# A change to a kernel

A Trainium2 kernel in raw Bass. Each change is traced through the code before it is run; then its result is given, and at the end why.

## The inputs

From the reference program:

~~~python
kernel_name = 'mk_conv_preact_d1_conv_nchw256_r2_ec796a'
_drawn_inputs = setup_inputs
def setup_inputs(seed: int=0):
    np.random.seed(seed)
    _w = jnp.asarray
    def _rec_inputs():
        import jax
        import jax.numpy as jnp
        _gk = jax.random.key(seed)
        x = -0.0002928 + 1 * jax.random.normal(jax.random.fold_in(_gk, 1), (4, 128, 32, 32), jnp.float32)
        return x
    x = _rec_inputs()
    def _L0_conv_setup():
        import jax, jax.numpy as jnp
        import numpy as np
        THRESHOLD = 10.0
        K = 24
        EPS = 1e-09
        BN_EPS = 1e-05
        key = jax.random.key(seed)
        k0, k1, k2, k3 = jax.random.split(key, 4)
        B, C, H, W = (4, 128, 32, 32)
        x = jax.random.normal(k0, (B, C, H, W), jnp.float32)
        fc_w = jax.random.normal(k1, (C, C), jnp.float32) * (1.0 / np.sqrt(C))
        fc_b = jax.random.normal(k2, (C,), jnp.float32) * 0.01
        dist_w = jax.random.normal(k3, (32, C), jnp.float32) * (1.0 / np.sqrt(C))
        bn_gamma = jnp.ones((C,), jnp.float32)
        bn_beta = jnp.zeros((C,), jnp.float32)
        return {'x': x, 'fc_w': fc_w, 'fc_b': fc_b, 'dist_w': dist_w, 'bn_gamma': bn_gamma, 'bn_beta': bn_beta}
    _L0_conv_all = _L0_conv_setup()
    _L0_conv_in = {k: v for k, v in _L0_conv_all.items() if k in ('fc_w', 'fc_b', 'dist_w', 'bn_gamma', 'bn_beta')}
    del _L0_conv_all
    return {'x': x, 'L0_conv_fc_w': _L0_conv_in['fc_w'], 'L0_conv_fc_b': _L0_conv_in['fc_b'], 'L0_conv_dist_w': _L0_conv_in['dist_w'], 'L0_conv_bn_gamma': _L0_conv_in['bn_gamma'], 'L0_conv_bn_beta': _L0_conv_in['bn_beta']}
def setup_inputs(seed=0):
    import zlib
    import numpy as np
    out = dict(_drawn_inputs(seed))
    spreads = {'L0_conv_bn_gamma': (1.0, 0.2), 'L0_conv_bn_beta': (0.0, 0.1)}
    factors = {}
    for name, (base, spread) in spreads.items():
        noise = np.random.default_rng([zlib.crc32(name.encode()), seed]).standard_normal(out[name].shape)
        drawn = base * np.exp(spread * noise) if base else spread * noise
        out[name] = jnp.asarray(drawn.astype(out[name].dtype))
    for name, factor in factors.items():
        out[name] = (out[name] * factor).astype(out[name].dtype)
    return out
~~~

## The kernel

This version passes the check below. Parts that the changes do not touch are left out, as marked.

~~~python
from contextlib import ExitStack
import concourse.bass as bass
from concourse import mybir
from concourse.alu_op_type import AluOpType as ALU
import numpy as np
ACT = mybir.ActivationFunctionType
AX = mybir.AxisListType
F32 = mybir.dt.float32
BF16 = mybir.dt.bfloat16
I32 = mybir.dt.int32
F32R = mybir.dt.float32r
P = 128
B, C, N, E = 4, 128, 1024, 32
TILES = N // P
ALL = B * TILES
HALF = N // 2
TH = TILES // 2
PIECES = 3
NEAREST = 24
CHUNK = 64
CHUNKS = N // CHUNK
GROUP = 4
GN_EPS, BN_EPS, DEG_EPS = 1e-5, 1e-5, 1e-9
assert GN_EPS == BN_EPS
KEYS = 8
HS = TILES
SIGNS = 3
THRS = 4
FLAGS = 4
XBUFS = 3
LAG = 3
AHEAD = 4
SCALE_STEP = {1: LAG, 2: LAG, 3: LAG - 1}
EMB_STEPS = {0: 1, 5: 2, 10: 3}
X_MIDDLE = {1: (0, 1), 4: (1, 0), 5: (1, 1), 9: (2, 0), 10: (2, 1), 19: (3, 0), 24: (3, 1)}
X_LOW = {2: (0, 1), 5: (1, 0), 6: (1, 1), 10: (2, 0), 11: (2, 1), 23: (3, 0), 25: (3, 1)}
X_STEPS = {3: [(1, 0)], 4: [(1, 1)], 8: [(2, 0)], 9: [(2, 1)], 18: [(3, 0), (3, 1)]}
T_BLOCKS = HALF // (C + 1)
T_BANKS = -(-TILES // T_BLOCKS)
ROWS = E + 2
SECOND = P // 2
LAST_IN = -float(np.nextafter(np.float32(100), np.float32(200))) / 2
FIRST_OUT = -float(np.nextafter(np.float32(-2 * LAST_IN), np.float32(200))) / 2
FULL = N - 2 * NEAREST
UNDER_BITS = int(np.float32(P - 0.5).view(np.int32))
KEY_SCALE = float(np.nextafter(np.float32(1), np.float32(0)))
SELF_NOISE = 2.0 ** -11
SELF_MOST = 49.0
LOWEST = -3.0e38
HIGHEST = -1.0e-20
C_GROUP, C_IDENT, C_SQ, C_LR = 0, P, 2 * P, 3 * P
C_END = C_LR + 4
def constants():
    c = np.zeros((P, C_END), np.float32)
    c[:, C_GROUP:C_GROUP + P] = np.kron(np.eye(P // GROUP), np.full((GROUP, GROUP), 1.0 / GROUP))
    c[:, C_IDENT:C_IDENT + P] = np.eye(P)
    for row in (0, SECOND):
        for copy in (0, SECOND):
            c[row:row + E, C_SQ + copy + E:C_SQ + copy + E + 2] = -0.5
        c[row:row + E, C_LR] = c[row:row + E, C_LR + 2] = 1.0
        c[row + E, C_LR + 1] = c[row + E + 1, C_LR] = 1.0
        c[row + E, C_LR + 2] = c[row + E + 1, C_LR + 3] = 1.0
    return c
def halves():
    return [(h, slice(h * HALF, (h + 1) * HALF)) for h in range(2)]
def build(nc, x, fc_wT, fc_b, dist_wide, gamma, beta, const, norm_rows, inv_rows, out):
    ctx = ExitStack()
    with ctx:
        def sb(name, shape, dt=F32):
            return ctx.enter_context(nc.sbuf_tensor(name, shape, dt))
        def ps(name, shape, dt=F32):
            return ctx.enter_context(nc.psum_tensor(name, shape, dt))
        def sem(name):
            return ctx.enter_context(nc.semaphore(name))
# ... lines 75 to 77 left out
        cst = sb("cst", [P, C_END])
# ... lines 79 to 81 left out
        bias = sb("bias", [P, 1])
# ... lines 83 to 96 left out
        left = sb("left", [P, 2, N])
        right = sb("right", [P, 2, HALF])
# ... lines 99 to 104 left out
        key = sb("key", [P, KEYS, N])
# ... lines 106 to 113 left out
        H = sb("H", [P, HS, N], BF16)
        HT = sb("HT", [P, 2, TILES, N], BF16)
        cs = sb("cs", [P, B, TILES])
        picked = sb("picked", [P, 1])
        rdv = sb("rdv", [P, B, TILES])
        rdvp = sb("rdvp", [P, 2, TILES], F32R)
        rde = sb("rde", [P, TILES])
        t32 = sb("t32", [P, N])
        tr32 = sb("tr32", [P, N])
        tp = sb("tp", [P, 2, PIECES, N], BF16)
# ... lines 124 to 129 left out
        pg = ps("pg", [P, 2, HALF])
        pt = ps("pt", [P, T_BANKS, HALF])
        po = ps("po", [P, 2, HALF])
        misc = ps("misc", [P, HALF])
        names = ("const_in d_in w_in x_in0 x_in1 x_in23 out_done setup ones_cols gstat gmean gdm gvar gsd gscale "
                 "xn0_ready xn_ready filled drained po_filled po_drained e_sq n_filled l_made r_made norm_out norm_in "
                 "x_hi x_res x_mid "
                 "x_lo limited signed lowered flagged flag_read clipped noise_made key_used h_ready h_used t_scaled t_hi t_res "
                 "t_mid t_lo rdv_ready rdv_out dvb_in spread dvb_made o_ready o_used y_ready step slow_step stats_done bn_sd "
                 "bn_affine silu_done summed filler_set").split()
        s = {n: sem("s_" + n) for n in names}
        ht_in = [sem(f"s_ht_in{t}") for t in range(TILES)]
        def x_cols(b, t, q, wide=C):
            at = q * C + (q > 0)
            return xp[:, b % XBUFS, t, at:at + wide]
        T_GROUPS = [[(0, 3), (3, 1)], [(4, 2), (6, 2)]]
        def flag_at(k):
            row = k % FLAGS * (P // FLAGS)
            return misc[row:row + 1, 0:1]
        def least_at(k):
            row = k % FLAGS * (P // FLAGS)
            return least[row:row + 1, 0:1]
        g_sums = [misc, misc, pt[:, 0, :]]
        block = ctx.enter_context(nc.Block())
        first_pairs = [("key", 0, t) for t in range(AHEAD)]
        def pairs_of_step(b, t):
            got = []
            k = b * TILES + t + AHEAD
            if k < ALL:
                got.append(("key", k // TILES, k % TILES))
            if (B - 1, 0) in X_STEPS.get(b * TILES + t, []):
                got.append(("x", B - 1, 0))
            return got
        pair = {f: p for p, f in enumerate(first_pairs + [f for b in range(B) for t in range(TILES)
                                                           for f in pairs_of_step(b, t)])}
        po_pair = {("emb", 0): 0, ("x", 0): 1, ("emb", 1): 2, ("x", 1): 3, ("emb", 2): 4, ("x", 2): 5, ("emb", 3): 6}
        def x_bank(b, h):
            return (po if ("x", b) in po_pair else pg)[:, h, :]
        GATHER = {}
        for b in range(1, B):
            first = SCALE_STEP[b] + (1 if b == B - 1 else 2)
# ... lines 171 to 175 left out
        RELEASE = {k: [k - LAG] if k >= LAG else [] for k in range(ALL)}
# ... lines 177 to 179 left out
        def parts(b):
            return [(0, HALF), (HALF, 3 * HALF // 2), (3 * HALF // 2, N)] if b == B - 1 else [(0, HALF), (HALF, N)]
        def out_bank(b, i):
            a, z = parts(b)[i]
            return (pt if b == B - 1 else po)[:, i, 0:z - a]
        SILUS = [(b, a, z) for b in range(B) for a, z in ([(0, HALF), (HALF, N)] if b == 0 else
                                                          parts(b) if b == B - 1 else [(0, N)])]
        SUMS = [(b, a, z) for b in range(B) for a, z in parts(b)]
        def silus_before(b, z):
            return 1 + [sb == b and sa < z <= sz for sb, sa, sz in SILUS].index(True)
        @block.sync
        def _(sp):
            sp.dma_start(x_sb[:, 0, 0:HALF], x[0, :, 0:HALF]).then_inc(s["x_in0"], 16)
            sp.dma_start(cst[:, :], const).then_inc(s["const_in"], 16)
            sp.wait_ge(s["x_in0"], 32)
            sp.dma_start(x_sb[:, 1, :], x[1]).then_inc(s["x_in1"], 16)
            sp.dma_start(x_sb[:, 2:B, :], x[2:B].rearrange("b c n -> c b n")).then_inc(s["x_in23"], 16)
            def norms_out(b):
                sp.wait_ge(s["r_made"], b + 1)
                sp.dma_start(norm_rows[b, :].rearrange("(h n) -> h n", h=2),
                             right[E:SECOND + E + 1:SECOND, b % 2, :]).then_inc(s["norm_out"], 16)
            def norms_in(b):
                sp.wait_ge(s["norm_out"], 16 * (b + 1))
                sp.dma_start(nsq[:, b, :], norm_rows[b, :].rearrange("(t p) -> p t", p=P),
                             allow_slow_non_contiguous=True).then_inc(s["norm_in"], 16)
            def inverse_out(b):
                sp.wait_ge(s["rdv_ready"], b + 1)
                sp.dma_start(inv_rows[b, :].rearrange("(t p) -> p t", p=P), rdv[:, b, :],
                             allow_slow_non_contiguous=True).then_inc(s["rdv_out"], 16)
            def inverse_in(b):
                if b > 1:
                    sp.wait_ge(s["o_used"], 2 * (b - 1))
                sp.wait_ge(s["rdv_out"], 16 * (b + 1))
                sp.dma_start(dvb[:, b % 2, :], inv_rows[b:b + 1, :].to_broadcast([P, N])).then_inc(s["dvb_in"], 16)
            def transpose(b, t):
                k = b * TILES + t
                if t == 0 and b > 1:
                    sp.wait_ge(s["o_ready"], 2 * (b - 1))
                sp.wait_ge(s["h_ready"], k + 1)
                sp.dma_start_transpose(HT[:, b % 2, :, t * P:(t + 1) * P], H[:, k % HS, :])\
                    .then_inc(ht_in[t], 16)
            norms_out(0)
            norms_in(0)
            norms_out(1)
            norms_in(1)
            for b in range(B):
                for t in range(TILES):
                    transpose(b, t)
                    if b > 0 and t == 0:
                        inverse_in(b - 1)
                    for step, image in EMB_STEPS.items():
                        if image > 1 and b * TILES + t == step + 2 - LAG:
                            norms_out(image)
                        if image > 1 and b * TILES + t == step + 3 - LAG:
                            norms_in(image)
                    if t == TILES - 1 and b < B - 1:
                        inverse_out(b)
            for i, (b, a, z) in enumerate(SUMS):
                sp.wait_ge(s["summed"], i + 1)
                sp.dma_start(out[b, :, a:z], y[:, b, a:z]).then_inc(s["out_done"], 16)
            sp.wait_ge(s["out_done"], 16 * len(SUMS))
        @block.tensor
        def _(pe):
            group = cst[:, C_GROUP:C_GROUP + P]
            sqsum = cst[:, C_SQ:C_SQ + P]
            def group_means(k, a, z):
                pe.wait_ge(s["gstat"], k + 1)
                pe.matmul(g_sums[k][:, 0:z - a], group, gn_mv[:, a:z, 0], start=True, stop=True).then_inc(s["gmean"], 1)
            def group_variances(k, a, z):
                pe.wait_ge(s["gdm"], k + 1)
                pe.matmul(g_sums[k][:, B:B + z - a], group, gn_q[:, a:z], start=True, stop=True).then_inc(s["gvar"], 1)
            def bank_free(p, h):
                if p > 0:
                    pe.wait_ge(s["drained"], 2 * (p - 1) + h + 1)
            def po_free(item, h):
                if po_pair[item] > 0:
                    pe.wait_ge(s["po_drained"], 2 * (po_pair[item] - 1) + h + 1)
            def embed(b):
                pe.wait_ge(s["d_in"], 16)
                if b > 0:
                    pe.wait_ge(s["xn_ready"], b)
                else:
                    pe.wait_ge(s["xn0_ready"], 2)
                for h in range(2):
                    po_free(("emb", b), h)
                    for row, half in ((0, h), (SECOND, 1 - h)):
                        rows = slice(row, row + SECOND)
                        mm = pe.matmul(po[rows, h, :], dW[:, rows], xn[:, b, half * HALF:(half + 1) * HALF], start=True,
                                       stop=False, skip_group_check=True)
                    mm.then_inc(s["po_filled"], 1)
            def norms(b):
                pe.wait_ge(s["e_sq"], b + 1)
                for h in range(2):
                    for row, half in ((0, h), (SECOND, 1 - h)):
                        rows = slice(row, row + SECOND)
                        src = slice(half * SECOND, half * SECOND + E)
                        mm = pe.matmul(po[rows, h, :], sqsum[src, rows], esq[src, :], start=False, stop=True,
                                       skip_group_check=True)
                    mm.then_inc(s["n_filled"], 1)
            def fill_x(b, h):
                if b == 0:
                    pe.wait_ge(s["w_in"], 16 * 4)
                if ("x", b) in po_pair:
                    po_free(("x", b), h)
                else:
                    bank_free(pair["x", b, 0], h)
                for i in range(TH):
                    n = h * HALF + i * P
                    mm = pe.matmul(x_bank(b, h)[:, i * C:(i + 1) * C], xn[:, b, n:n + P], wT[:, :], start=True, stop=True,
                                   skip_group_check=True)
                mm.then_inc(s["po_filled" if ("x", b) in po_pair else "filled"], 1)
            def fill_key(b, t):
                p = pair["key", b, t]
                if t == 0:
                    pe.wait_ge(s["r_made"], b + 1)
                    pe.wait_ge(s["l_made"], 2 * b + 2)
                for h in range(2):
                    bank_free(p, h)
                    rows = slice(h * SECOND, (h + 1) * SECOND)
                    at = (t * P + h * HALF) % N
                    pe.matmul(pg[:, h, :], left[rows, b % 2, at:at + P], right[rows, b % 2, :],
                              start=True, stop=True).then_inc(s["filled"], 1)
            def flag(k):
                pe.wait_ge(s["lowered"], k + 1)
                if k >= FLAGS:
                    pe.wait_ge(s["flag_read"], k - FLAGS + 1)
                pe.matmul(flag_at(k), low[:, k % THRS:k % THRS + 1], one[:, :], start=True,
                          stop=True).then_inc(s["flagged"], 1)
            def scatter(k):
                b, t = divmod(k, TILES)
                if t == 0:
                    pe.wait_ge(s["x_lo"], 2 * (b + 1))
                    if b == 0:
                        pe.wait_ge(s["ones_cols"], 1)
                        pe.wait_ge(s["gsd"], 3)
                    if b > 0:
                        pe.wait_ge(s["t_scaled"], 2 * b)
                pe.wait_ge(s["h_ready"], k + 1)
                for j in range(TILES):
                    lhs = H[:, k % HS, j * P:(j + 1) * P]
                    at = j % T_BLOCKS * (C + 1)
                    for q in range(PIECES):
                        wide = C + 1 if q == 0 else C
                        mm = pe.matmul(pt[:, j // T_BLOCKS, at:at + wide], lhs, x_cols(b, t, q, wide),
                                       start=(t == 0 and j % T_BLOCKS == 0 and q == 0),
                                       stop=(t == TILES - 1 and q == PIECES - 1), skip_group_check=True)
                mm.then_inc(s["h_used"], 1)
            gathered = [0] * B
            def gather_order(b):
                n = len(parts(b))
                if b == B - 1:
                    return [(part, q) for part in range(n) for q in range(PIECES)]
                return [(part, q) for q in range(PIECES) for part in range(n)]
            def gather(b, n):
                for i in range(gathered[b], gathered[b] + n):
# ... lines 335 to 339 left out
                    if q == 0 and j == 0 and b == 0:
                        pe.wait_ge(s["po_drained"], 2 * po_pair["emb", B - 1] + part + 1)
                    if q == 0 and j == 0 and 0 < b < B - 1:
                        pe.wait_ge(s["o_used"], 2 * (b - 1) + part + 1)
# ... lines 344 to 348 left out
                    if q == PIECES - 1 and j == TILES - 1:
                        mm.then_inc(s["o_ready"], 1)
                gathered[b] += n
            def spread_inverse(b):
                pe.wait_ge(s["rdv_ready"], b + 1)
                pe.wait_ge(s["setup"], 3)
                for h in range(2):
                    pe.wait_ge(s["drained"], 2 * (len(pair) - 1) + h + 1)
                    for i in range(TH):
                        t = h * TH + i
                        for q in range(2):
                            mm = pe.matmul(pg[:, h, i * P:(i + 1) * P], rdvp[:, q, t:t + 1].to_broadcast([P, P]),
                                           ident_r[:, :], start=(q == 0), stop=(q == 1), skip_group_check=True)
                    mm.then_inc(s["spread"], 1)
            def keep_busy(n):
                for i in range(n):
                    pe.matmul(pt[:, 1, :], filler[:, 0:P], filler[:, :], start=True, stop=True,
                              skip_group_check=True)
            pe.wait_ge(s["filler_set"], 2)
            keep_busy(12)
            pe.wait_ge(s["const_in"], 16)
            group_means(0, 0, 1)
            keep_busy(2)
# ... lines 372 to 378 left out
            group_variances(1, 1, 2)
            fill_key(0, 1)
            fill_key(0, 2)
            for h in range(2):
                fill_x(0, h)
            fill_key(0, 3)
            group_means(2, 2, B)
            keep_busy(3)
            for b in range(B):
                for t in range(TILES):
                    k = b * TILES + t
                    settled = RELEASE[k - 1] if k > 0 else []
                    if b > 0 and t == SCALE_STEP[b]:
                        for kk in settled:
                            scatter(kk)
                    if k + AHEAD < ALL:
                        fill_key((k + AHEAD) // TILES, (k + AHEAD) % TILES)
                    early = k >= ALL - 3
                    if early:
# ... lines 398 to 404 left out
                        norms(EMB_STEPS[k - 1])
                    for bb, h in X_STEPS.get(k, []):
                        fill_x(bb, h)
                    if k > 0 and not early:
                        flag(k - 1)
                    if k == 1:
                        group_variances(2, 2, B)
# ... lines 412 to 421 left out
        def _(act):
            act.dma_start(x_sb[:, 0, HALF:N], x[0, :, HALF:N]).then_inc(s["x_in0"], 16)
            act.dma_start(dW[:, :], dist_wide).then_inc(s["d_in"], 16)
            act.dma_start(wT[:, :], fc_wT).then_inc(s["w_in"], 16)
            act.dma_start(bias[:, :], fc_b).then_inc(s["w_in"], 16)
            act.dma_start(gb[:, 0:1], gamma).then_inc(s["w_in"], 16)
            act.dma_start(gb[:, 1:2], beta).then_inc(s["w_in"], 16)
            act.wait_ge(s["setup"], 1)
            act.activation(warm[:, :], eps_col[:, :], ACT.Sqrt)
            def group_sd(k, a, z):
                act.wait_ge(s["gvar"], k + 1)
                act.activation(gn_sd[:, a:z], g_sums[k][:, B:B + z - a], ACT.Sqrt, bias=eps_col[:, :]).then_inc(s["gsd"], 1)
            def squares(b):
                act.wait_ge(s["po_filled"], 2 * po_pair["emb", b] + 1)
                act.activation(esq[:, :], po[:, 0, :], ACT.Square).then_inc(s["e_sq"], 1)
            def copy_left(b, h):
                act.wait_ge(s["n_filled"], 2 * b + h + 1)
                act.activation(left[:, b % 2, h * HALF:(h + 1) * HALF], po[:, h, :], ACT.Identity,
                               scale=cst[:, C_LR:C_LR + 1], bias=cst[:, C_LR + 1:C_LR + 2]).then_inc(s["l_made"], 1)
            def copy_right(b):
                if b > 1:
                    act.wait_ge(s["norm_out"], 16 * (b - 1))
                act.activation(right[:, b % 2, :], po[:, 0, :], ACT.Identity, scale=cst[:, C_LR + 2:C_LR + 3],
                               bias=cst[:, C_LR + 3:C_LR + 4]).then_inc(s["r_made"], 1)
            def operands(b, h):
                copy_left(b, h)
                if h == 0:
                    copy_right(b)
                    act.wait_ge(s["r_made"], b + 1)
                act.wait_ge(s["l_made"], 2 * b + h + 1)
                act.sem_inc(s["po_drained"], 1)
            def first_operands():
                copy_left(0, 1)
                act.wait_ge(s["r_made"], 1)
                copy_left(0, 0)
                act.wait_ge(s["l_made"], 2)
                for h in range(2):
                    act.sem_inc(s["po_drained"], 1)
            def drain_x(b, h):
                cols = slice(h * HALF, (h + 1) * HALF)
                if ("x", b) in po_pair:
                    act.wait_ge(s["po_filled"], 2 * po_pair["x", b] + h + 1)
                else:
                    act.wait_ge(s["filled"], 2 * pair["x", b, 0] + h + 1)
                if b > 0:
                    act.wait_ge(s["x_lo"], 2 * (b - 1) + h + 1)
                if b >= XBUFS:
                    act.wait_ge(s["h_used"], TILES * (b - XBUFS + 1))
                act.activation(x32[:, cols], x_bank(b, h), ACT.Copy).then_inc(s["x_hi"], 1)
                act.wait_ge(s["x_hi"], 4 * b + 2 * h + 1)
                act.sem_inc(s["po_drained" if ("x", b) in po_pair else "drained"], 1)
                act.activation(x_cols(b, slice(h * TH, (h + 1) * TH), 0),
                               x32[:, cols].rearrange("p (t c) -> p t c", c=C), ACT.Copy).then_inc(s["x_hi"], 1)
            def drain_key(b, t):
                p = pair["key", b, t]
                k = b * TILES + t
                for h, cols in halves():
                    act.wait_ge(s["filled"], 2 * p + h + 1)
                    if h == 0 and k >= KEYS:
                        act.wait_ge(s["key_used"], k - KEYS + 1)
                    act.activation(key[:, k % KEYS, cols], pg[:, h, :], ACT.Copy).then_inc(s["drained"], 1)
            def mark(k):
                b, t = divmod(k, TILES)
                act.wait_ge(s["limited"], k + 1)
                if k >= SIGNS:
                    act.wait_ge(s["clipped"], k - SIGNS + 1)
                act.activation(sign[:, k % SIGNS, :], key[:, k % KEYS, :], ACT.Sign, scale=-KEY_SCALE,
                               bias=thr[:, k % THRS:k % THRS + 1], accum_out=cs[:, b, t:t + 1]).then_inc(s["signed"], 1)
            def t_high(b):
                for h, cols in halves():
                    act.wait_ge(s["t_scaled"], 2 * b + h + 1)
                    if h == 0 and b > 1:
                        act.wait_ge(s["o_ready"], 2 * (b - 1))
                    act.activation(tp[:, b % 2, 0, cols], t32[:, cols], ACT.Copy).then_inc(s["t_hi"], 1)
            def t_middle(b):
                for h, cols in halves():
                    act.wait_ge(s["t_res"], 2 * b + h + 1)
                    act.activation(tp[:, b % 2, 1, cols], tr32[:, cols], ACT.Copy).then_inc(s["t_mid"], 1)
            def spread_copy(b):
                for h, cols in halves():
                    act.wait_ge(s["spread"], h + 1)
                    act.activation(dvb[:, b % 2, cols], pg[:, h, :], ACT.Copy).then_inc(s["dvb_made"], 1)
            group_sd(0, 0, 1)
            squares(0)
            first_operands()
            drain_key(0, 0)
            group_sd(1, 1, 2)
            drain_key(0, 1)
            drain_key(0, 2)
            for h in range(2):
                drain_x(0, h)
            drain_key(0, 3)
            for b in range(B):
                for t in range(TILES):
                    k = b * TILES + t
                    if k > 0:
                        mark(k - 1)
                    if k == 2:
                        group_sd(2, 2, B)
                    if k - 2 in EMB_STEPS:
                        operands(EMB_STEPS[k - 2], 1)
# ... lines 523 to 538 left out
            act.wait_ge(s["stats_done"], 1)
            act.activation(bn_s[:, 0:1], bn_mv[:, 1:2], ACT.Sqrt, bias=eps_col[:, :]).then_inc(s["bn_sd"], 1)
            act.wait_ge(s["bn_affine"], 2)
            for b, a, z in SILUS:
                act.activation(y[:, b, a:z], y[:, b, a:z], ACT.Silu, scale=bn_s[:, 2:3],
                               bias=bn_s[:, 3:4]).then_inc(s["silu_done"], 1)
        @block.gpsimd
        def _(pool):
            pool.memset(filler[:, :].bitcast(F32), 1.0).then_inc(s["filler_set"], 1)
            pool.memset(one[:, :], 1.0).then_inc(s["filler_set"], 1)
            pool.memset(eps_col[:, :], GN_EPS).then_inc(s["setup"], 1)
            def normalise(b):
                pool.tensor_scalar(xn[:, b, :], x_sb[:, b, :], gn_nm[:, b:b + 1], gn_rs[:, b:b + 1],
                                   ALU.add, ALU.mult).then_inc(s["xn_ready"], 1)
            def x_tiles(a, h):
                return a[:, h * HALF:(h + 1) * HALF].rearrange("p (t c) -> p t c", c=C)
            def x_piece(b, h, q):
                return x_cols(b, slice(h * TH, (h + 1) * TH), q)
            def x_middle(b, h):
                pool.wait_ge(s["x_hi"], 4 * b + 2 * h + 2)
                pool.tensor_tensor(x_tiles(xr32, h), x_tiles(x32, h), x_piece(b, h, 0), ALU.subtract)\
                    .then_inc(s["x_res"], 1)
                pool.wait_ge(s["x_res"], 2 * b + h + 1)
                pool.tensor_copy(x_piece(b, h, 1), x_tiles(xr32, h)).then_inc(s["x_mid"], 1)
            def x_low(b, h):
                pool.wait_ge(s["x_mid"], 2 * b + h + 1)
                pool.tensor_tensor(x_piece(b, h, 2), x_tiles(xr32, h), x_piece(b, h, 1), ALU.subtract)\
                    .then_inc(s["x_lo"], 1)
            def t_residual(b):
                for h, cols in halves():
                    pool.wait_ge(s["t_hi"], 2 * b + h + 1)
                    pool.tensor_tensor(tr32[:, cols], t32[:, cols], tp[:, b % 2, 0, cols], ALU.subtract)\
                        .then_inc(s["t_res"], 1)
            def t_low(b):
                for h, cols in halves():
                    pool.wait_ge(s["t_mid"], 2 * b + h + 1)
                    pool.tensor_tensor(tp[:, b % 2, 2, cols], tr32[:, cols], tp[:, b % 2, 1, cols], ALU.subtract)\
                        .then_inc(s["t_lo"], 1)
            def residual(b, h):
                pool.wait_ge(s["o_used"], 2 * b + h + 1)
                pool.tensor_tensor(y[:, b, h * HALF:(h + 1) * HALF], prod[:, h, :], xn[:, b, h * HALF:(h + 1) * HALF],
                                   ALU.add).then_inc(s["y_ready"], 1)
            def adjacency(k):
                b, t = divmod(k, TILES)
                pool.wait_ge(s["signed"], k + 1)
                if k >= THRS:
                    pool.wait_ge(s["flagged"], k - THRS + 1)
                pool.tensor_scalar(low[:, k % THRS:k % THRS + 1], cs[:, b, t:t + 1], float(FULL), None, ALU.is_ge)\
                    .then_inc(s["lowered"], 1)
                if k >= HS:
                    pool.wait_ge(s["h_used"], k - HS + 1)
                    pool.wait_ge(ht_in[k % HS], 16 * (k // HS))
                pool.tensor_scalar(H[:, k % HS, :], sign[:, k % SIGNS, :], -1.0, -0.5, ALU.add, ALU.mult)\
                    .then_inc(s["clipped"], 1)
            def self_noise(b):
                pool.wait_ge(s["norm_in"], 16 * (b + 1))
                if b > 0:
                    pool.wait_ge(s["noise_made"], 3 * b)
                pool.tensor_scalar(vast[:, :], nsq[:, b, :], -SELF_MOST / SELF_NOISE, LOWEST, ALU.is_lt, ALU.mult)\
                    .then_inc(s["noise_made"], 1)
                pool.tensor_scalar(noise[:, b, :], nsq[:, b, :], SELF_NOISE, HIGHEST, ALU.mult, ALU.min)\
                    .then_inc(s["noise_made"], 1)
                pool.wait_ge(s["noise_made"], 3 * b + 2)
                pool.tensor_tensor(noise[:, b, :], noise[:, b, :], vast[:, :], ALU.add).then_inc(s["noise_made"], 1)
            self_noise(0)
            pool.wait_ge(s["gscale"], 2)
            pool.wait_ge(s["x_in1"], 16)
            normalise(1)
            x_middle(0, 0)
            x_low(0, 0)
            pool.wait_ge(s["const_in"], 16)
            pool.tensor_copy(ident_b[:, :], cst[:, C_IDENT:C_IDENT + P]).then_inc(s["setup"], 1)
            pool.tensor_copy(ident_r[:, :], cst[:, C_IDENT:C_IDENT + P]).then_inc(s["setup"], 1)
            for b in range(B):
                for t in range(TILES):
# ... lines 614 to 620 left out
                    if k == 4:
                        pool.wait_ge(s["gscale"], 3)
                        pool.wait_ge(s["x_in23"], 16)
                        normalise(2)
                    if k == 7:
                        normalise(3)
                    if t == TILES - 2 and b + 1 < B:
                        self_noise(b + 1)
                    if b > 0 and t == SCALE_STEP[b] + 1:
                        t_residual(b - 1)
# ... lines 631 to 640 left out
        def _(dve):
            chain = [0]
            def signal(ins):
                chain[0] += 1
                ins.then_inc(s["step"], 1)
                return chain[0]
            def link(ins):
                dve.wait_ge(s["step"], signal(ins))
            def group_stats(a, z):
                for b in range(a, z):
                    for h in range(2):
                        ins = dve.bn_stats(gn_stats[:, b, h, :], x_sb[:, b, h * HALF:(h + 1) * HALF])
                return signal(ins)
            def group_moments(a, z):
                for b in range(a, z):
                    ins = dve.bn_aggr(gn_mv[:, b, :], gn_stats[:, b, :, :])
                ins.then_inc(s["gstat"], 1)
            def group_scale(k, a, z):
                dve.wait_ge(s["gmean"], k + 1)
                moved = signal(dve.tensor_tensor(gn_dm[:, a:z], gn_mv[:, a:z, 0], g_sums[k][:, 0:z - a], ALU.subtract))
                signal(dve.tensor_scalar(gn_nm[:, a:z], g_sums[k][:, 0:z - a], -1.0, None, ALU.mult))
                dve.wait_ge(s["step"], moved)
                for b in range(a, z):
                    ins = dve.scalar_tensor_tensor(gn_q[:, b:b + 1], gn_dm[:, b:b + 1], gn_dm[:, b:b + 1],
                                                   gn_mv[:, b:b + 1, 1], ALU.mult, ALU.add)
                ins.then_inc(s["gdm"], 1)
            def group_inverse(k, a, z):
                dve.wait_ge(s["gsd"], k + 1)
                dve.reciprocal(gn_rs[:, a:z], gn_sd[:, a:z]).then_inc(s["gscale"], 1)
            def candidates(k, chunks):
                if 0 in chunks:
                    dve.wait_ge(s["drained"], 2 * pair["key", k // TILES, k % TILES] + (1 if k == 0 else 2))
                for c in chunks:
                    if k == 0 and c == CHUNKS // 2:
                        dve.wait_ge(s["drained"], 2 * pair["key", 0, 0] + 2)
                    ins = dve.max(cand[:, k % 2, c, :], key[:, k % KEYS, c * CHUNK:(c + 1) * CHUNK])
                if CHUNKS - 1 in chunks:
                    signal(ins)
            def limit(k):
                b, t = divmod(k, TILES)
                def ahead(first, end):
                    if k + 1 < ALL:
                        candidates(k + 1, range(first, end))
# ... lines 684 to 707 left out
            def read_flag(k):
                dve.wait_ge(s["flagged"], k + 1)
                dve.tensor_copy(least_at(k), flag_at(k)).then_inc(s["flag_read"], 1)
            def release(k):
                dve.wait_ge(s["flag_read"], k + 1)
                dve.wait_ge(s["clipped"], k + 1)
                under = dve.value_load(least_at(k).bitcast(I32))
                with dve.If(under < UNDER_BITS):
                    pick(k)
                with dve.Else():
                    dve.nop()
                dve.sem_inc(s["h_ready"], 1)
                dve.sem_inc(s["key_used"], 1)
# ... lines 721 to 724 left out
                def then(ins):
                    steps[0] += 1
                    ins.then_inc(s["slow_step"], 1)
                    dve.wait_ge(s["slow_step"], steps[0])
# ... lines 729 to 740 left out
            def scale_t(b):
# ... lines 742 to 744 left out
                full = TILES // T_BLOCKS
                for js, banks, n in ((slice(0, full * T_BLOCKS), slice(0, full), T_BLOCKS),
                                     (slice(full * T_BLOCKS, TILES), slice(full, T_BANKS), TILES - full * T_BLOCKS)):
                    cols = pt[:, banks, C:n * (C + 1):C + 1]
                    ins = dve.tensor_scalar(rde[:, js].rearrange("p (a n) -> p a n", n=n), cols, DEG_EPS, None, ALU.max)
                link(ins)
                link(dve.reciprocal(rde[:, :], rde[:, :]))
                for h, groups in enumerate(T_GROUPS):
                    for j, n in groups:
                        blocks = pt[:, j // T_BLOCKS, j % T_BLOCKS * (C + 1):(j % T_BLOCKS + n) * (C + 1)]
                        ins = dve.tensor_tensor(t32[:, j * C:(j + n) * C].rearrange("p (j c) -> p j c", c=C),
# ... lines 756 to 758 left out
            def split_last_t(b):
                for h, cols in halves():
                    dve.wait_ge(s["t_hi"], 2 * b + h + 1)
                    dve.tensor_tensor(tr32[:, cols], t32[:, cols], tp[:, b % 2, 0, cols], ALU.subtract)\
                        .then_inc(s["t_res"], 1)
                for h, cols in halves():
                    dve.wait_ge(s["t_mid"], 2 * b + h + 1)
                    dve.tensor_tensor(tp[:, b % 2, 2, cols], tr32[:, cols], tp[:, b % 2, 1, cols], ALU.subtract)\
                        .then_inc(s["t_lo"], 1)
            def invert_dv(b):
                link(dve.tensor_scalar(rdv[:, b, :], cs[:, b, :], -0.5, N / 2, ALU.mult, ALU.add))
                link(dve.tensor_scalar(rdv[:, b, :], rdv[:, b, :], DEG_EPS, None, ALU.max))
                if b < B - 1:
                    dve.reciprocal(rdv[:, b, :], rdv[:, b, :]).then_inc(s["rdv_ready"], 1)
                else:
                    link(dve.reciprocal(rdv[:, b, :], rdv[:, b, :]))
                    link(dve.tensor_copy(rdvp[:, 0, :], rdv[:, b, :]))
                    dve.tensor_tensor(rdvp[:, 1, :], rdv[:, b, :], rdvp[:, 0, :].bitcast(F32), ALU.subtract)\
                        .then_inc(s["rdv_ready"], 1)
            def out_part(b, i):
                a, z = parts(b)[i]
                dve.wait_ge(s["o_ready"], 2 * b + i + 1)
                if b > 0:
                    dve.wait_ge(s["y_ready"], 2 * (b - 1) + a // HALF + 1)
                if b < B - 1:
                    dve.wait_ge(s["dvb_in"], 16 * (b + 1))
                else:
                    dve.wait_ge(s["dvb_made"], a // HALF + 1)
                dve.tensor_tensor(prod[:, a // HALF, a % HALF:a % HALF + z - a],
                                  out_bank(b, i), dvb[:, b % 2, a:z], ALU.mult)\
                    .then_inc(s["o_used"], 1)
            def y_stats(b, h):
                dve.wait_ge(s["y_ready"], 2 * b + h + 1)
                return dve.bn_stats(bn_st[:, 2 * b + h, :], y[:, b, h * HALF:(h + 1) * HALF])
            dve.memset(xp[:, :, :, C:C + 1], 1.0).then_inc(s["ones_cols"], 1)
            dve.wait_ge(s["x_in0"], 32)
            dve.wait_ge(s["step"], group_stats(0, 1))
# ... lines 796 to 864 left out
def kernel(x, L0_conv_fc_w, L0_conv_fc_b, L0_conv_dist_w, L0_conv_bn_gamma, L0_conv_bn_beta):
# ... lines 866 to 880 left out
    args = [nc.dram_tensor(k, a.shape, mybir.dt.from_np(a.dtype), kind="ExternalInput").ap()
            for k, a in arrays.items()]
    out = nc.dram_tensor("out", (B, C, N), F32, kind="ExternalOutput").ap()
    norm_rows = nc.dram_tensor("norm_rows", (B, N), F32, kind="Internal").ap()
    inv_rows = nc.dram_tensor("inv_rows", (B, N), F32, kind="Internal").ap()
# ... lines 886 to 889 left out
~~~

## The check

Each version is built for the chip and then run in the instruction-level simulator with its race detector on. The run must end, and the outputs must be finite and agree with the reference within bounds. A version can fail by a data race, a semaphore race, a deadlock, NaN or inf, wrong values, a read of memory that it has not written, or a refusal by the build. The simulator fills memory that was never written with NaN and refuses most reads of bytes that still belong to an earlier tile.

## Change 1, to the kernel above

~~~diff
--- before.py
+++ after.py
@@ -31,10 +31,10 @@
 LAG = 3
 AHEAD = 4
 SCALE_STEP = {1: LAG, 2: LAG, 3: LAG - 1}
-EMB_STEPS = {0: 1, 5: 2, 10: 3}
-X_MIDDLE = {1: (0, 1), 4: (1, 0), 5: (1, 1), 9: (2, 0), 10: (2, 1), 19: (3, 0), 24: (3, 1)}
-X_LOW = {2: (0, 1), 5: (1, 0), 6: (1, 1), 10: (2, 0), 11: (2, 1), 23: (3, 0), 25: (3, 1)}
-X_STEPS = {3: [(1, 0)], 4: [(1, 1)], 8: [(2, 0)], 9: [(2, 1)], 18: [(3, 0), (3, 1)]}
+EMB_STEPS = {0: 1, 6: 2, 11: 3}
+X_MIDDLE = {2: (0, 0), 3: (0, 1), 5: (1, 0), 6: (1, 1), 10: (2, 0), 11: (2, 1), 19: (3, 0), 24: (3, 1)}
+X_LOW = {2: (0, 0), 3: (0, 1), 5: (1, 0), 6: (1, 1), 11: (2, 0), 12: (2, 1), 23: (3, 0), 25: (3, 1)}
+X_STEPS = {4: [(1, 0)], 5: [(1, 1)], 9: [(2, 0)], 10: [(2, 1)], 18: [(3, 0), (3, 1)]}
 T_BLOCKS = HALF // (C + 1)
 T_BANKS = -(-TILES // T_BLOCKS)
 ROWS = E + 2
@@ -117,6 +117,7 @@
         picked = sb("picked", [P, 1])
         rdv = sb("rdv", [P, B, TILES])
         rdvp = sb("rdvp", [P, 2, TILES], F32R)
+        inv = sb("inv", [TILES, P])
         rde = sb("rde", [P, TILES])
         t32 = sb("t32", [P, N])
         tr32 = sb("tr32", [P, N])
@@ -131,8 +132,8 @@
         pt = ps("pt", [P, T_BANKS, HALF])
         po = ps("po", [P, 2, HALF])
         misc = ps("misc", [P, HALF])
-        names = ("const_in d_in w_in x_in0 x_in1 x_in23 out_done setup ones_cols gstat gmean gdm gvar gsd gscale "
-                 "xn0_ready xn_ready filled drained po_filled po_drained e_sq n_filled l_made r_made norm_out norm_in "
+        names = ("const_in d_in w_in x_in0 x_in1 x0_filled x_in23 out_done setup ones_cols gstat gmean gdm gvar gsd gscale "
+                 "xn0_ready xn_ready filled drained po_filled po_drained e_sq n_filled l_made r_made norm_out norm_in r_in r_clear turned rows_made "
                  "x_hi x_res x_mid "
                  "x_lo limited signed lowered flagged flag_read clipped noise_made key_used h_ready h_used t_scaled t_hi t_res "
                  "t_mid t_lo rdv_ready rdv_out dvb_in spread dvb_made o_ready o_used y_ready step slow_step stats_done bn_sd "
@@ -149,6 +150,7 @@
         def least_at(k):
             row = k % FLAGS * (P // FLAGS)
             return least[row:row + 1, 0:1]
+        turned = pt[0:TILES, T_BANKS - 1, HALF - P:HALF]
         g_sums = [misc, misc, pt[:, 0, :]]
         block = ctx.enter_context(nc.Block())
         first_pairs = [("key", 0, t) for t in range(AHEAD)]
@@ -162,9 +164,9 @@
             return got
         pair = {f: p for p, f in enumerate(first_pairs + [f for b in range(B) for t in range(TILES)
                                                            for f in pairs_of_step(b, t)])}
-        po_pair = {("emb", 0): 0, ("x", 0): 1, ("emb", 1): 2, ("x", 1): 3, ("emb", 2): 4, ("x", 2): 5, ("emb", 3): 6}
+        po_pair = {("emb", 0): 0, ("emb", 1): 1, ("x", 1): 2, ("emb", 2): 3, ("x", 2): 4, ("emb", 3): 5}
         def x_bank(b, h):
-            return (po if ("x", b) in po_pair else pg)[:, h, :]
+            return pt[:, T_BANKS - 1, :] if b == 0 else (po if ("x", b) in po_pair else pg)[:, h, :]
         GATHER = {}
         for b in range(1, B):
             first = SCALE_STEP[b] + (1 if b == B - 1 else 2)
@@ -194,18 +196,29 @@
             sp.wait_ge(s["x_in0"], 32)
             sp.dma_start(x_sb[:, 1, :], x[1]).then_inc(s["x_in1"], 16)
             sp.dma_start(x_sb[:, 2:B, :], x[2:B].rearrange("b c n -> c b n")).then_inc(s["x_in23"], 16)
+            def right_in(b):
+                sp.wait_ge(s["l_made"], 2 * b + 1)
+                sp.wait_ge(s["r_clear"], 1)
+                if b > 1:
+                    sp.wait_ge(s["filled"], 2 * pair["key", b - 2, TILES - 1] + 2)
+                    sp.wait_ge(s["r_in"], 64 * (b - 1))
+                for row in (0, SECOND):
+                    sp.dma_start(right[row:row + E, b % 2, :], left[row:row + E, b % 2, 0:HALF]).then_inc(s["r_in"], 16)
+                for to, src in ((E, E + 1), (E + 1, E)):
+                    sp.dma_start(right[to:SECOND + to + 1:SECOND, b % 2, :],
+                                 left[src:SECOND + src + 1:SECOND, b % 2, 0:HALF]).then_inc(s["r_in"], 16)
             def norms_out(b):
-                sp.wait_ge(s["r_made"], b + 1)
+                if b == 0:
+                    sp.wait_ge(s["l_made"], 2)
                 sp.dma_start(norm_rows[b, :].rearrange("(h n) -> h n", h=2),
-                             right[E:SECOND + E + 1:SECOND, b % 2, :]).then_inc(s["norm_out"], 16)
+                             left[E + 1:SECOND + E + 2:SECOND, b % 2, 0:HALF]).then_inc(s["norm_out"], 16)
             def norms_in(b):
                 sp.wait_ge(s["norm_out"], 16 * (b + 1))
                 sp.dma_start(nsq[:, b, :], norm_rows[b, :].rearrange("(t p) -> p t", p=P),
                              allow_slow_non_contiguous=True).then_inc(s["norm_in"], 16)
             def inverse_out(b):
-                sp.wait_ge(s["rdv_ready"], b + 1)
-                sp.dma_start(inv_rows[b, :].rearrange("(t p) -> p t", p=P), rdv[:, b, :],
-                             allow_slow_non_contiguous=True).then_inc(s["rdv_out"], 16)
+                sp.wait_ge(s["rows_made"], b + 1)
+                sp.dma_start(inv_rows[b, :].rearrange("(t p) -> t p", p=P), inv[:, :]).then_inc(s["rdv_out"], 16)
             def inverse_in(b):
                 if b > 1:
                     sp.wait_ge(s["o_used"], 2 * (b - 1))
@@ -220,20 +233,22 @@
                     .then_inc(ht_in[t], 16)
             norms_out(0)
             norms_in(0)
+            right_in(1)
             norms_out(1)
             norms_in(1)
             for b in range(B):
                 for t in range(TILES):
                     transpose(b, t)
                     if b > 0 and t == 0:
+                        inverse_out(b - 1)
+                    if b > 0 and t == 1:
                         inverse_in(b - 1)
                     for step, image in EMB_STEPS.items():
                         if image > 1 and b * TILES + t == step + 2 - LAG:
+                            right_in(image)
                             norms_out(image)
                         if image > 1 and b * TILES + t == step + 3 - LAG:
                             norms_in(image)
-                    if t == TILES - 1 and b < B - 1:
-                        inverse_out(b)
             for i, (b, a, z) in enumerate(SUMS):
                 sp.wait_ge(s["summed"], i + 1)
                 sp.dma_start(out[b, :, a:z], y[:, b, a:z]).then_inc(s["out_done"], 16)
@@ -279,7 +294,9 @@
             def fill_x(b, h):
                 if b == 0:
                     pe.wait_ge(s["w_in"], 16 * 4)
-                if ("x", b) in po_pair:
+                    if h > 0:
+                        pe.wait_ge(s["x_hi"], 1)
+                elif ("x", b) in po_pair:
                     po_free(("x", b), h)
                 else:
                     bank_free(pair["x", b, 0], h)
@@ -287,11 +304,11 @@
                     n = h * HALF + i * P
                     mm = pe.matmul(x_bank(b, h)[:, i * C:(i + 1) * C], xn[:, b, n:n + P], wT[:, :], start=True, stop=True,
                                    skip_group_check=True)
-                mm.then_inc(s["po_filled" if ("x", b) in po_pair else "filled"], 1)
+                mm.then_inc(s["x0_filled" if b == 0 else "po_filled" if ("x", b) in po_pair else "filled"], 1)
             def fill_key(b, t):
                 p = pair["key", b, t]
                 if t == 0:
-                    pe.wait_ge(s["r_made"], b + 1)
+                    pe.wait_ge(s["r_made"], 1) if b == 0 else pe.wait_ge(s["r_in"], 64 * b)
                     pe.wait_ge(s["l_made"], 2 * b + 2)
                 for h in range(2):
                     bank_free(p, h)
@@ -314,6 +331,7 @@
                         pe.wait_ge(s["gsd"], 3)
                     if b > 0:
                         pe.wait_ge(s["t_scaled"], 2 * b)
+                        pe.wait_ge(s["rows_made"], b)
                 pe.wait_ge(s["h_ready"], k + 1)
                 for j in range(TILES):
                     lhs = H[:, k % HS, j * P:(j + 1) * P]
@@ -349,6 +367,10 @@
                     if q == PIECES - 1 and j == TILES - 1:
                         mm.then_inc(s["o_ready"], 1)
                 gathered[b] += n
+            def turn_inverse(b):
+                pe.wait_ge(s["rdv_ready"], b + 1)
+                pe.matmul(turned, rdv[:, b, :], cst[:, C_IDENT:C_IDENT + P], start=True, stop=True, skip_group_check=True)\
+                    .then_inc(s["turned"], 1)
             def spread_inverse(b):
                 pe.wait_ge(s["rdv_ready"], b + 1)
                 pe.wait_ge(s["setup"], 3)
@@ -379,8 +401,7 @@
             group_variances(1, 1, 2)
             fill_key(0, 1)
             fill_key(0, 2)
-            for h in range(2):
-                fill_x(0, h)
+            fill_x(0, 0)
             fill_key(0, 3)
             group_means(2, 2, B)
             keep_busy(3)
@@ -391,6 +412,7 @@
                     if b > 0 and t == SCALE_STEP[b]:
                         for kk in settled:
                             scatter(kk)
+                        turn_inverse(b - 1)
                     if k + AHEAD < ALL:
                         fill_key((k + AHEAD) // TILES, (k + AHEAD) % TILES)
                     early = k >= ALL - 3
@@ -405,6 +427,8 @@
                         norms(EMB_STEPS[k - 1])
                     for bb, h in X_STEPS.get(k, []):
                         fill_x(bb, h)
+                    if k == 2:
+                        fill_x(0, 1)
                     if k > 0 and not early:
                         flag(k - 1)
                     if k == 1:
@@ -438,16 +462,11 @@
                 act.wait_ge(s["n_filled"], 2 * b + h + 1)
                 act.activation(left[:, b % 2, h * HALF:(h + 1) * HALF], po[:, h, :], ACT.Identity,
                                scale=cst[:, C_LR:C_LR + 1], bias=cst[:, C_LR + 1:C_LR + 2]).then_inc(s["l_made"], 1)
-            def copy_right(b):
-                if b > 1:
+            def operands(b, h):
+                if h == 0 and b > 1:
                     act.wait_ge(s["norm_out"], 16 * (b - 1))
-                act.activation(right[:, b % 2, :], po[:, 0, :], ACT.Identity, scale=cst[:, C_LR + 2:C_LR + 3],
-                               bias=cst[:, C_LR + 3:C_LR + 4]).then_inc(s["r_made"], 1)
-            def operands(b, h):
+                    act.wait_ge(s["r_in"], 64 * (b - 2))
                 copy_left(b, h)
-                if h == 0:
-                    copy_right(b)
-                    act.wait_ge(s["r_made"], b + 1)
                 act.wait_ge(s["l_made"], 2 * b + h + 1)
                 act.sem_inc(s["po_drained"], 1)
             def first_operands():
@@ -459,7 +478,9 @@
                     act.sem_inc(s["po_drained"], 1)
             def drain_x(b, h):
                 cols = slice(h * HALF, (h + 1) * HALF)
-                if ("x", b) in po_pair:
+                if b == 0:
+                    act.wait_ge(s["x0_filled"], h + 1)
+                elif ("x", b) in po_pair:
                     act.wait_ge(s["po_filled"], 2 * po_pair["x", b] + h + 1)
                 else:
                     act.wait_ge(s["filled"], 2 * pair["x", b, 0] + h + 1)
@@ -469,7 +490,8 @@
                     act.wait_ge(s["h_used"], TILES * (b - XBUFS + 1))
                 act.activation(x32[:, cols], x_bank(b, h), ACT.Copy).then_inc(s["x_hi"], 1)
                 act.wait_ge(s["x_hi"], 4 * b + 2 * h + 1)
-                act.sem_inc(s["po_drained" if ("x", b) in po_pair else "drained"], 1)
+                if b > 0:
+                    act.sem_inc(s["po_drained" if ("x", b) in po_pair else "drained"], 1)
                 act.activation(x_cols(b, slice(h * TH, (h + 1) * TH), 0),
                                x32[:, cols].rearrange("p (t c) -> p t c", c=C), ACT.Copy).then_inc(s["x_hi"], 1)
             def drain_key(b, t):
@@ -508,14 +530,14 @@
             group_sd(1, 1, 2)
             drain_key(0, 1)
             drain_key(0, 2)
-            for h in range(2):
-                drain_x(0, h)
             drain_key(0, 3)
             for b in range(B):
                 for t in range(TILES):
                     k = b * TILES + t
                     if k > 0:
                         mark(k - 1)
+                    if k in (1, 2):
+                        drain_x(0, k - 1)
                     if k == 2:
                         group_sd(2, 2, B)
                     if k - 2 in EMB_STEPS:
@@ -547,6 +569,7 @@
             pool.memset(filler[:, :].bitcast(F32), 1.0).then_inc(s["filler_set"], 1)
             pool.memset(one[:, :], 1.0).then_inc(s["filler_set"], 1)
             pool.memset(eps_col[:, :], GN_EPS).then_inc(s["setup"], 1)
+            pool.memset(right[:, 1, :], 0.0).then_inc(s["r_clear"], 1)
             def normalise(b):
                 pool.tensor_scalar(xn[:, b, :], x_sb[:, b, :], gn_nm[:, b:b + 1], gn_rs[:, b:b + 1],
                                    ALU.add, ALU.mult).then_inc(s["xn_ready"], 1)
@@ -604,8 +627,6 @@
             pool.wait_ge(s["gscale"], 2)
             pool.wait_ge(s["x_in1"], 16)
             normalise(1)
-            x_middle(0, 0)
-            x_low(0, 0)
             pool.wait_ge(s["const_in"], 16)
             pool.tensor_copy(ident_b[:, :], cst[:, C_IDENT:C_IDENT + P]).then_inc(s["setup"], 1)
             pool.tensor_copy(ident_r[:, :], cst[:, C_IDENT:C_IDENT + P]).then_inc(s["setup"], 1)
@@ -624,7 +645,7 @@
                         normalise(2)
                     if k == 7:
                         normalise(3)
-                    if t == TILES - 2 and b + 1 < B:
+                    if t == TILES - 3 and b + 1 < B:
                         self_noise(b + 1)
                     if b > 0 and t == SCALE_STEP[b] + 1:
                         t_residual(b - 1)
@@ -745,10 +766,16 @@
                 full = TILES // T_BLOCKS
                 for js, banks, n in ((slice(0, full * T_BLOCKS), slice(0, full), T_BLOCKS),
                                      (slice(full * T_BLOCKS, TILES), slice(full, T_BANKS), TILES - full * T_BLOCKS)):
+                    if n < T_BLOCKS and b < B - 1:
+                        dve.wait_ge(s["turned"], b + 1)
                     cols = pt[:, banks, C:n * (C + 1):C + 1]
                     ins = dve.tensor_scalar(rde[:, js].rearrange("p (a n) -> p a n", n=n), cols, DEG_EPS, None, ALU.max)
                 link(ins)
                 link(dve.reciprocal(rde[:, :], rde[:, :]))
+                if b < B - 1:
+                    if b > 0:
+                        dve.wait_ge(s["rdv_out"], 16 * b)
+                    dve.tensor_copy(inv[:, :], turned).then_inc(s["rows_made"], 1)
                 for h, groups in enumerate(T_GROUPS):
                     for j, n in groups:
                         blocks = pt[:, j // T_BLOCKS, j % T_BLOCKS * (C + 1):(j % T_BLOCKS + n) * (C + 1)]
~~~

### Trace

1. The hunks in order.
 - Step tables: embeddings 2 and 3 and x of images 1 and 2 move one step later, except image 1 in `X_LOW`; half 0 of x of image 0 enters `X_MIDDLE` and `X_LOW`, and half 1 moves later in both.
 - New SBUF tensor `inv` [8, 128]; new semaphores `x0_filled`, `r_in`, `r_clear`, `turned`, `rows_made`.
 - New PSUM view `turned` in the last `pt` bank. `po_pair` loses x of image 0, which moves to that bank.
 - SP: `right_in` fills `right` by four DMAs, `norms_out` reads `left`, `inverse_out` reads `inv`, and the inverse calls move.
 - PE: `fill_x`, `fill_key`, `scatter` waits, `turn_inverse`, and `fill_x(0, 1)` at k = 2.
 - ACT: `copy_right` goes, and `drain_x(0, h)` moves to k = 1 and 2.
 - Pool: memset of `right[:, 1, :]`, `x_middle(0, 0)`/`x_low(0, 0)` leave the prologue, `self_noise` is one step earlier.
 - DVE: `scale_t` waits `turned` and copies it to `inv`.

2. Geometry of `turned`. T_BLOCKS = 512 // 129 = 3 and T_BANKS = 3. Bank 2 holds blocks 6 and 7, columns 0 to 257. `turned` is partitions 0-7, columns 384 to 511, so the bytes are disjoint. The matmul takes stationary `rdv[:, b, :]` [128, 8] and moving identity [128, 128], both fp32, giving [8, 128] with row t = tile t. `inv_rows` as `"(t p) -> t p"` then matches, and `inv` adds only 512 bytes per partition.

3. Does its `start=True` destroy partial sums? The Trainium skill's PSUM page says that such a matmul clears the written-bits of the whole bank in the quadrants written, but not the data. For b = 1 it is issued at k = 11 after `settled` = RELEASE[10] = [7], the last scatter of image 0. The next scatter, tile 8, has `start` at j = 6, q = 0. No group is open in bank 2 between them. For b = 3 (k = 26) the adjustments of RELEASE are left out. `SCALE_STEP` marks the step at which the previous image's last scatter is issued first.

4. Bank 2 between PE and DVE. `scale_t` first reads banks 0 and 1. Before bank 2 it has `dve.wait_ge(s["turned"], b + 1)`, and the next PE writer waits `t_scaled` 2b and `rows_made` b. Fill keys after `turn_inverse` use `pg`. No same-bank overlap remains.

5. Can `turned` and `rdv_ready` wait in a circle? PE waits `rdv_ready` b+1 at step 11, DVE waits `turned` in `scale_t(0)`. This needs `invert_dv(0)` ahead of `scale_t(0)` on DVE. The DVE main loop is left out, so that order is unseen. The inverse needs only `cs` after release of tile 7, which scatter 7 and hence `scale_t(0)` need too. No printed line shows a cycle.

6. `inv` reuse: the second copy waits `rdv_out` 16, the third 32. SP reaches `inverse_out(0)` after `transpose(1, 0)` and `inverse_out(1)` after `transpose(2, 0)`, each waiting `rows_made`. `inverse_in(0)` now follows `transpose(1, 1)`, needing h_ready 10, released at DVE step 12. Adjacency of tile 17 needs `transpose(1, 1)`, which precedes that wait. `inverse_in(2)` follows `transpose(3, 1)`, tile 25, before the last tiles' steps. DRAM reads wait `rdv_out` 16(b+1), so they are ordered.

7. Contents of `right`. By `constants`, left rows 0-31 hold e, row 32 ones, row 33 the norm, and likewise at 64. Right wants row 32 norm, row 33 ones. The DMAs with (to, src) = (32, 33) and (33, 32) touch rows 32, 96 and 33, 97, which is the swap. Both old copies took `po[:, 0, :]` for columns 0 to 511, so the half arrangement agrees. Partition stepping stays in dim 0.

8. Rows 34-63 and 98-127 of `right` are read by the 64-row matmuls. Slot 1 gets zeros from the memset, and `r_clear` precedes the DMAs. Slot 0's image-0 contents come from the holder of `r_made`; ACT's `first_operands` never called `copy_right`, so that writer is elsewhere and untouched. The DMAs of image 2 leave those rows alone.

9. `r_in` counts: 4 × 16 = 64 per image. Image 2 is issued after `r_in` ≥ 64 and `filled` of key (0, 7); image 3 after 128 and key (1, 7). PE waits 64, 128, 192 for b = 1, 2, 3. Different images are never in flight together, so each wait names one set. Does ACT overwrite `left` under a DMA? For b = 3 it waits norm_out 32 and r_in 64, covering image 1. For b = 2 it waits norm_out 16; image 0 has no `right_in`. That holds.

10. Norms: image 0 makes left half 1, then half 0, and `norms_out(0)` waits l_made 2. Later images make half 0 first, and `right_in` waits 2b+1 just ahead of `norms_out`. Row 33 is the value formerly in right row 32. `self_noise(1..3)` at k = 5, 13, 21 waits norm_in 32, 48, 64. SP issues those before its loop, at iteration 6 and at iteration 11.

11. SP progress: iteration 5 reaches `right_in(2)` with h_ready 6 (DVE step 8), needed by PE at k = 12. Iteration 10 reaches `right_in(3)` with l_made 7 from ACT k = 12, needed at k = 20. Iteration 8 waits `rows_made` 1 from step 11. None depends on a later consumer.

12. x of image 0. PE fills bank 2 half 0 before the loop (`keep_busy` uses bank 1, the third group sums bank 0). ACT at k = 1 reads after `x0_filled` 1 and increments x_hi. PE at k = 2 waits x_hi 1 before overwriting. ACT at k = 2 waits 2. Could ACT's k = 2 wait block PE's `fill_key(0, 6)`? That fill needs key 5 drained; with four keys drained in the prologue and one per step, key 5 is drained at k = 1. The exact line is left out. Scatter 0 at k = 4 waits x_lo 2, which covers the bank reads.

13. Pool at k = 2 runs middle and low of the same half. `x_low(0, 0)` waits x_mid 1, so middle must stand first within the step; those dispatch lines are left out. x_hi targets 2 and 4 come from ACT k = 1 and 2, with no pool result beyond those needed.

14. `po_pair`: order emb 0, emb 1, x 1, emb 2, x 2, emb 3 matches steps 0, 4-5, 6, 9-10, 11. Drained counts reach 12; gather of image 0 waits 11 and 12, met by `operands(3, 1)` at ACT k = 13. Image 0's `drain_x` no longer increments `po_drained`, consistently. PE's gather starts about k = 13, and ACT's k = 13 operands need norms issued at PE k = 12.

15. Every count and ordering visible closes. The riskiest new access is the `turned` matmul in the scatter's bank; `pe.wait_ge(s["rows_made"], b)` and the `turned` wait on DVE close it. Residual risk is a deadlock through the unseen DVE or pool order. The forecast is a pass.

Verdict before the run: it passes the check (chance of passing: 83 in 100).

### Result

The version failed with a semaphore race.

~~~text
SemaphoreRace: SP (I-119) increments semaphore 127:s_norm_in from 48 to 64 and is not ordered after Pool (I-2197)'s wait for it >= 48, which can be met by SP (I-94) (incremented it to 48) and also by this update: on hardware the wait may pass after either.
~~~

## Trying a fix

Pool's wait for 48 is `self_noise(2)`, at k = 13; the update from 48 to 64 is `norms_in(3)`, issued in SP iteration 11. That iteration needs only `h_ready` 12, which implies neither Pool's k = 13 wait nor completion of `norms_in(2)`, issued in iteration 6. `norms_in(3)` waits for `norm_out` only. The old `inverse_out(0)`, over 128 partitions and waited for through `rdv_out`, likely ordered that earlier completion across its engines. The change narrows its outer dimension to `TILES` = 8, so it no longer covers the engines of the 128-partition load. A repair can order each `norm_in` increment after the previous ones; a wait in `norms_in` does so directly, without depending on Pool. `inverse_in` has the same form: only left-out DVE order may separate its `dvb_in` increments, so it gets the same wait.

~~~diff
--- before.py
+++ after.py
@@ -214,4 +214,6 @@
                              left[E + 1:SECOND + E + 2:SECOND, b % 2, 0:HALF]).then_inc(s["norm_out"], 16)
             def norms_in(b):
+                if b > 0:
+                    sp.wait_ge(s["norm_in"], 16 * b)
                 sp.wait_ge(s["norm_out"], 16 * (b + 1))
                 sp.dma_start(nsq[:, b, :], norm_rows[b, :].rearrange("(t p) -> p t", p=P),
@@ -221,4 +223,6 @@
                 sp.dma_start(inv_rows[b, :].rearrange("(t p) -> t p", p=P), inv[:, :]).then_inc(s["rdv_out"], 16)
             def inverse_in(b):
+                if b > 0:
+                    sp.wait_ge(s["dvb_in"], 16 * b)
                 if b > 1:
                     sp.wait_ge(s["o_used"], 2 * (b - 1))
~~~

SP now observes `norm_in` 48 before `norms_in(3)` can add to it, so that increment follows everything `self_noise(2)` counted; `dvb_in` gets the same order. Each new wait names DMAs already issued by SP, whose own waits are already met, so it adds no circular wait. Counts and memory stay the same. The remaining risk is another ordering that the wider inverse DMA supplied, or a fault in left-out consumers that this race hid. Chance of passing: 76 in 100.

The patched version passed the check.

The run confirms that the race on `norm_in` is gone; the patched version was not run on a chip. The `norms_in` wait cures it and keeps all of the change. It gives up overlap between successive loads, and SP's later DMAs queue behind the wait. The `inverse_in` wait was a precaution that rests on left-out DVE order; no run tested it alone, nor the reading that the old `inverse_out` had supplied the order.

## Why change 1 failed

For a wait for at least a count, an uncounted increment is safe when it is ordered after the wait or after the increments that the wait counted. Reaching the value is not enough. The race message shows the rule.

The Trainium skill's page on DMA bandwidth and descriptors gives the hardware reason: a DMA's engines finish independently, so a later DMA's partial increments can fill an earlier count. A chip could pass at 48 with part of `nsq[:, 2, :]` not landed. That outcome was not run on a chip.

Before the change no line waited on SP for `norm_in` either. `inverse_out(0)` followed `norms_in(2)`, and `inverse_in(0)` waited for its `rdv_out` before `norms_in(3)`. That is the likely protection, and no run separates it from the shifted steps. In the failing version the two calls still stand between `norms_in(2)` and `norms_in(3)`, but the store now has 8 rows outermost, so its completion would cover only 8 of the 16 engines.

The trace in hindsight. Step 10 went wrong. It wrote "`self_noise(1..3)` at k = 5, 13, 21 waits norm_in 32, 48, 64. SP issues those before its loop, at iteration 6 and at iteration 11", and checked only that each count would be reached. It assumed that a reached count names its DMA.

Step 9 asked the right question for `r_in`, where `right_in` waits `64 * (b - 1)`. The failing version's `norms_in` has no such line; the patched version adds one.

The neighbouring case closes: `norms_in(1)` follows `l_made` 3, which needs `normalise(1)`, placed on Pool after `self_noise(0)`. That contrast was available before the run. Step 15's "Every count and ordering visible closes" is false for this semaphore, and its residual risk, a deadlock, was the wrong kind.

To carry over. When a change moves or reshapes a DMA, or moves the wait on its counting semaphore, check for each wait below the final count that the next increment is ordered after it, or that the next DMA is issued only once that count has been reached, as `right_in` is.
